# A change to a kernel

A Trainium2 kernel in Tile for eight cores. Each change is traced through the code before it is run; then its result is given, and at the end why.

## The inputs

From the reference program:

~~~python
kernel_name = 'mk_macaron_d1_jaxref_r8_3621d6'
_drawn_inputs = setup_float32
def setup_float32(seed: int=0):
    np.random.seed(seed)
    _w = jnp.asarray
    def _L0_attn_setup():
        import jax, jax.numpy as jnp
        import numpy as np
        B, N, DE, H, DH = (2, 128, 128, 16, 64)
        DK = H * DH
        MIN_EXP = -30.0
        EPS = 0.0001
        key = jax.random.key(0)
        ks = jax.random.split(key, 8)
        def g(i, shape, sc=1.0):
            return jax.random.normal(ks[i], shape, jnp.float32) * sc
        freqs = 10000.0 ** (-np.arange(DH // 2, dtype=np.float64) / (DH // 2))
        omega = jnp.asarray(np.tile(freqs[None, :], (H, 1)), jnp.float32)
        return {'x': g(0, (B, N, DE)), 'Wq': g(1, (DE, 2 * DK), 1.0 / np.sqrt(DE)), 'Wk': g(2, (DE, 2 * DK), 1.0 / np.sqrt(DE)), 'Wv': g(3, (DE, 2 * DK), 1.0 / np.sqrt(DE)), 'Wo': g(4, (2 * DK, DE), 1.0 / np.sqrt(2 * DK)), 'omega': omega, 'mu_raw': g(5, (H,)) - 2.0, 'sigma_raw': g(6, (H,)), 'eta_raw': jnp.ones((H,), jnp.float32), 'gamma_raw': jnp.ones((H,), jnp.float32), 'tau': jnp.ones((H,), jnp.float32), 'nu_raw': jnp.ones((H,), jnp.float32) * 4.0}
    _L0_attn_in = _L0_attn_setup()
    def _L0_ffn_setup():
        import jax, jax.numpy as jnp
        import numpy as np
        B, S, D = (4, 256, 128)
        E, K = (8, 2)
        H = 176
        key = jax.random.key(0)
        kx, kr, k1, k2, k3 = jax.random.split(key, 5)
        s = 0.02
        return {'x': jax.random.normal(kx, (B, S, D), dtype=jnp.float32), 'w_router': jax.random.normal(kr, (E, D), dtype=jnp.float32) * s, 'w1': jax.random.normal(k1, (E, D, H), dtype=jnp.float32) * s, 'w2': jax.random.normal(k2, (E, H, D), dtype=jnp.float32) * s, 'w3': jax.random.normal(k3, (E, D, H), dtype=jnp.float32) * s}
    _L0_ffn_in = _L0_ffn_setup()
    _d = {'L0_attn_x': _L0_attn_in['x'], 'L0_attn_Wq': _L0_attn_in['Wq'], 'L0_attn_Wk': _L0_attn_in['Wk'], 'L0_attn_Wv': _L0_attn_in['Wv'], 'L0_attn_Wo': _L0_attn_in['Wo'], 'L0_attn_omega': _L0_attn_in['omega'], 'L0_attn_mu_raw': _L0_attn_in['mu_raw'], 'L0_attn_sigma_raw': _L0_attn_in['sigma_raw'], 'L0_attn_eta_raw': _L0_attn_in['eta_raw'], 'L0_attn_gamma_raw': _L0_attn_in['gamma_raw'], 'L0_attn_tau': _L0_attn_in['tau'], 'L0_attn_nu_raw': _L0_attn_in['nu_raw'], 'L0_ffn_w_router': _L0_ffn_in['w_router'], 'L0_ffn_w1': _L0_ffn_in['w1'], 'L0_ffn_w2': _L0_ffn_in['w2'], 'L0_ffn_w3': _L0_ffn_in['w3']}
    _x0 = _d['L0_attn_x']
    _d['L0_attn_x'] = jax.random.normal(jax.random.fold_in(jax.random.key(0), 1), (8, 512, 128), dtype=_x0.dtype)
    del _x0
    return _d
def setup_float32(seed=0):
    import zlib
    import numpy as np
    out = dict(_drawn_inputs(seed))
    spreads = {'L0_attn_eta_raw': (1.0, 0.6),
     'L0_attn_gamma_raw': (1.0, 0.6),
     'L0_attn_tau': (1.0, 0.2),
     'L0_attn_nu_raw': (4.0, 0.6)}
    factors = {'L0_ffn_w_router': 8.0, 'L0_ffn_w1': 8.0, 'L0_ffn_w2': 8.0, 'L0_ffn_w3': 8.0}
    for name, (base, spread) in spreads.items():
        noise = np.random.default_rng([zlib.crc32(name.encode()), seed]).standard_normal(out[name].shape)
        drawn = base * np.exp(spread * noise) if base else spread * noise
        out[name] = jnp.asarray(drawn.astype(out[name].dtype))
    for name, factor in factors.items():
        out[name] = (out[name] * factor).astype(out[name].dtype)
    return out
def setup_inputs():
    return {k: jnp.asarray(v).astype(jnp.bfloat16) for k, v in setup_float32(0).items()}
~~~

## The kernel

This version passes the check below. Lines that stand in the diff are not repeated here, as marked.

~~~python
import math
import concourse.bass as bass
import concourse.tile as tile
from concourse import mybir
A = mybir.ActivationFunctionType
O = mybir.AluOpType
F32, BF, F32R, I32 = mybir.dt.float32, mybir.dt.bfloat16, mybir.dt.float32r, mybir.dt.int32
GROUPS = [list(range(8))]
C8 = ("core_a", "core_b", "hbm")
NG = 4
MAGIC = 12582912.0
TWO_PI = 2.0 * math.pi
PI_HI = 6.28125
PI_LO = TWO_PI - PI_HI
def input_shard_spec():
    spec = {"L0_attn_x": (None, C8, None), "L0_attn_omega": (C8, None)}
    for n in ("mu_raw", "sigma_raw", "eta_raw", "gamma_raw", "tau", "nu_raw"):
        spec["L0_attn_" + n] = (C8,)
    return spec
def kernel(tc, ins, outs):
    nc = tc.nc
    V, S, P, T = nc.vector, nc.scalar, nc.gpsimd, nc.tensor
# ... lines 23 to 32 stand in the diff
        pm = es.enter_context(tc.tile_pool(name="pm", bufs=2, space=bass.MemoryType.PSUM))
        py = es.enter_context(tc.tile_pool(name="py", bufs=1, space=bass.MemoryType.PSUM))
        def mmt(shape, dtype=F32, name="mm"):
            return pm.tile(shape, dtype, name=name, tag="mm")
        xb = cst.tile([128, NG, 128], BF, name="xb")
        xflat = x[:, :, :].rearrange("(g b) f d -> (b f) g d", g=NG)
        for g in range(NG):
# ... lines 40 to 51 stand in the diff
        w1 = cst.tile([128, 8, 176], BF, name="w1")
# ... lines 53 to 59 stand in the diff
        wkk = cst.tile([128, 2, 128], BF, name="wkk")
        wv = cst.tile([128, 2, 128], BF, name="wv")
        wo = cst.tile([128, 2, 128], BF, name="wo")
        for t, n in ((wq, "Wq"), (wkk, "Wk"), (wv, "Wv")):
            nc.sync.dma_start(out=t[:], in_=ins["L0_attn_" + n][:, :].rearrange("d (c k) -> d c k", c=2)[:, :, bass.ds(pid * 128, 128)])
        nc.sync.dma_start(out=wo[:], in_=ins["L0_attn_Wo"][:, :].rearrange("(c k) d -> k c d", c=2)[bass.ds(pid * 128, 128), :, :])
        identf = cst.tile([128, 128], F32, name="identf")
        identb = cst.tile([128, 128], BF, name="identb")
        P.memset(identf[:], 0.0)
        P.affine_select(out=identf[:], in_=identf[:], pattern=[[-1, 128]], compare_op=O.not_equal, fill=1.0, base=0, channel_multiplier=1)
        V.tensor_copy(identb[:], identf[:])
        mask = cst.tile([128, 128], F32, name="mask")
        P.memset(mask[:], 0.0)
        P.affine_select(out=mask[:], in_=mask[:], pattern=[[-1, 128]], compare_op=O.is_ge, fill=-1e20, base=0, channel_multiplier=1)
        sel = cst.tile([128, 2, 2], BF, name="sel")
        V.memset(sel[:], 0.0)
# ... lines 76 to 91 stand in the diff
        S.activation(em[:], pf[:, 0, :], A.Exp, scale=-1.0)
        V.tensor_scalar(em[:], em[:], 1.0, None, O.add)
        mu = cst.tile([128, 2], F32, name="mu")
        V.reciprocal(mu[:], em[:])
        V.tensor_scalar(mu[:], mu[:], 1e-4, None, O.add)
        sp = cst.tile([128, 4, 2], F32, name="sp")
        ab = cst.tile([128, 4, 2], F32, name="ab")
        S.activation(ab[:], pf[:, 1:5, :], A.Abs)
        S.activation(ab[:], ab[:], A.Exp, scale=-1.0)
        S.activation(ab[:], ab[:], A.Ln, bias=1.0)
        V.scalar_tensor_tensor(out=sp[:], in0=pf[:, 1:5, :], scalar=0.0, in1=ab[:], op0=O.max, op1=O.add)
        rmu = cst.tile([128, 2], F32, name="rmu")
        V.reciprocal(rmu[:], mu[:])
        nA = cst.tile([128, 2], F32, name="nA")
        V.scalar_tensor_tensor(out=nA[:], in0=sp[:, 0, :], scalar=-0.5, in1=rmu[:], op0=O.mult, op1=O.mult)
        AB = cst.tile([128, 2], F32, name="AB")
        V.tensor_tensor(out=AB[:], in0=sp[:, 1, :], in1=sp[:, 2, :], op=O.add)
        V.tensor_tensor(out=AB[:], in0=AB[:], in1=nA[:], op=O.subtract)
        nlnu = cst.tile([128, 2], F32, name="nlnu")
        S.activation(nlnu[:], sp[:, 3, :], A.Ln)
        V.tensor_scalar(nlnu[:], nlnu[:], -1.0, None, O.mult)
        coef = cst.tile([128, 2], F32, name="coef")
        V.tensor_scalar(coef[:], sp[:, 3, :], 64.0, -0.5, O.add, O.mult)
        V.tensor_tensor(out=coef[:], in0=coef[:], in1=pf[:, 5, :], op=O.mult)
        cz = cst.tile([128, 2], F32, name="cz")
        V.tensor_scalar(cz[:], coef[:], 0.0, -1e-12, O.is_equal, O.mult)
        V.tensor_tensor(out=coef[:], in0=coef[:], in1=cz[:], op=O.add)
        rc = cst.tile([128, 2], F32, name="rc")
        V.reciprocal(rc[:], coef[:])
        rc32 = cst.tile([128, 2], F32, name="rc32")
        V.tensor_scalar(rc32[:], rc[:], -32.0, None, O.mult)
        nmu = cst.tile([128, 2], F32, name="nmu")
        V.tensor_scalar(nmu[:], mu[:], -1.0, None, O.mult)
# ... lines 125 to 134 stand in the diff
            e2 = wk1.tile([128, 512], F32, name="e2")
            S.activation(e2[:], cl[:, 0, :], A.Exp, scale=2.0)
            lv = wk1.tile([128, 512], F32, name="lv")
            S.activation(lv[:], e2[:], A.Ln, scale=nA[:, hs], bias=AB[:, hs])
# ... lines 139 to 254 stand in the diff
                for j, (w, scl) in enumerate(((wq, 1.0), (wkk, -2.0))):
# ... lines 256 to 262 stand in the diff
                    J = 2 * half + k
                    T.matmul(p1[:, 256 * k : 256 * k + 256], xt[:, 128 * J : 128 * J + 128], M[:])
# ... lines 265 to 270 stand in the diff
                    for c in range(2):
# ... lines 272 to 277 stand in the diff
                    P.tensor_tensor(
                        out=DG[:, h, j, :, :],
                        in0=identf[:].unsqueeze(1).to_broadcast([128, 4, 128]),
# ... lines 281 to 350 stand in the diff
~~~

## The check

Each version is built for the chip and then run in the instruction-level simulator with its race detector on. The run must end, and the outputs must be finite and agree with the reference within bounds. A version can fail by a data race, a semaphore race, a deadlock, NaN or inf, wrong values, a read of memory that it has not written, or a refusal by the build. The simulator fills memory that was never written with NaN and refuses most reads of bytes that still belong to an earlier tile. Tile gives a tile its slot at its first write; tiles of one tag take their slots in the order in which the code first writes them, while other ready work may be reordered; a deadlock over slots is found when the kernel is built.

## Change 1, to the kernel above

~~~diff
--- before.py
+++ after.py
@@ -23,10 +23,13 @@
     out = outs[0]
     x = ins["L0_attn_x"]
     from contextlib import ExitStack
+    ACT = mybir.EngineType.Activation
     with ExitStack() as es:
+        es.enter_context(tc.manual_schedule(engines={ACT}))
         cst = es.enter_context(tc.tile_pool(name="cst", bufs=1))
         wk = es.enter_context(tc.tile_pool(name="wk", bufs=2))
         wk1 = es.enter_context(tc.tile_pool(name="wk1", bufs=1))
+        fw = es.enter_context(tc.tile_pool(name="fw", bufs=1))
         wk3 = es.enter_context(tc.tile_pool(name="wk3", bufs=3))
         px = es.enter_context(tc.tile_pool(name="px", bufs=3, space=bass.MemoryType.PSUM))
         pt = es.enter_context(tc.tile_pool(name="pt", bufs=2, space=bass.MemoryType.PSUM))
@@ -40,12 +43,12 @@
             nc.sync.dma_start(out=xb[:, g, :], in_=x[2 * g : 2 * g + 2, :, :].rearrange("b f d -> (b f) d"))
         prm = cst.tile([128, 6, 2], BF, name="prm")
         for k, n in enumerate(("mu_raw", "sigma_raw", "eta_raw", "gamma_raw", "nu_raw", "tau")):
-            nc.scalar.dma_start(out=prm[:, k, :], in_=ins["L0_attn_" + n][:].unsqueeze(0).to_broadcast([128, 2]))
+            nc.sync.dma_start(out=prm[:, k, :], in_=ins["L0_attn_" + n][:].unsqueeze(0).to_broadcast([128, 2]))
         omb = cst.tile([128, 1], BF, name="omb")
         om_d = ins["L0_attn_omega"]
         for h in range(2):
             for s in range(2):
-                nc.scalar.dma_start(out=omb[64 * h + 32 * s : 64 * h + 32 * s + 32, 0:1], in_=om_d[h, :].unsqueeze(1))
+                nc.sync.dma_start(out=omb[64 * h + 32 * s : 64 * h + 32 * s + 32, 0:1], in_=om_d[h, :].unsqueeze(1))
         wrT_b = cst.tile([128, 8], BF, name="wrT_b")
         wr_b = cst.tile([8, 128], BF, name="wr_b")
         nc.sync.dma_start(out=wr_b[:], in_=ins["L0_ffn_w_router"][:, :])
@@ -53,7 +56,7 @@
         w3 = cst.tile([128, 8, 176], BF, name="w3")
         w2 = cst.tile([128, 11, 128], BF, name="w2")
         nc.sync.dma_start(out=w1[:], in_=ins["L0_ffn_w1"][:, :, :].rearrange("e d h -> d e h"))
-        nc.scalar.dma_start(out=w3[:], in_=ins["L0_ffn_w3"][:, :, :].rearrange("e d h -> d e h"))
+        nc.sync.dma_start(out=w3[:], in_=ins["L0_ffn_w3"][:, :, :].rearrange("e d h -> d e h"))
         nc.sync.dma_start(out=w2[:], in_=ins["L0_ffn_w2"][:, :, :].rearrange("e h d -> (e h) d").rearrange("(c p) d -> p c d", p=128))
         pid = nc.sync.partition_id()
         wq = cst.tile([128, 2, 128], BF, name="wq")
@@ -76,16 +79,140 @@
         for h in range(2):
             V.memset(sel[64 * h : 64 * h + 64, 0, h : h + 1], 1.0)
             V.memset(sel[64 * h : 64 * h + 64, 1, h : h + 1], 0.25)
-        io = cst.tile([128, 3, 512], I32, name="io")
+        io = wk.tile([128, 3, 512], I32, name="io", tag="DG")
         P.iota(io[:, 0, :], pattern=[[-1, 512]], base=384, channel_multiplier=1)
         P.iota(io[:, 1, :], pattern=[[1, 512]], base=0, channel_multiplier=-1)
         P.iota(io[:, 2, :], pattern=[[1, 512]], base=0, channel_multiplier=0)
-        dtf = cst.tile([128, 3, 512], F32, name="dtf")
-        S.activation(dtf[:], io[:], A.Abs)
+        dtf = wk.tile([128, 3, 512], F32, name="dtf", tag="DG")
         ps = mmt([128, 8], BF)
         T.transpose(ps[:], wr_b[:], identb[0:8, 0:8])
         wrT = cst.tile([128, 8], F32, name="wrT")
         V.tensor_copy(wrT[:], ps[:])
+        eps = cst.tile([128, 1], F32, name="eps")
+        V.memset(eps[:], 1e-5)
+        mhalf = cst.tile([128, 1], F32, name="mhalf")
+        V.memset(mhalf[:], -0.5)
+        ebase = cst.tile([128, 8], F32, name="ebase")
+        V.memset(ebase[:], math.e)
+        def layernorm(src, dst):
+            st = wk.tile([128, 6], F32, name="ln_st")
+            mv = wk.tile([128, 2], F32, name="ln_mv")
+            V.bn_stats(out=st[:], in_=src)
+            V.bn_aggr(out=mv[:], in_=st[:])
+            rs = wk.tile([128, 1], F32, name="ln_rs")
+            V.tensor_scalar(rs[:], mv[:, 1:2], 1e-5, None, O.add)
+            P.tensor_tensor(out=rs[:], in0=rs[:], in1=mhalf[:], op=O.pow)
+            V.tensor_scalar(dst, src, mv[:, 0:1], rs[:], O.subtract, O.mult)
+        def ffn_route(src, xdt, pool_exp, tag):
+            xn = wk.tile([128, 128], F32, name="f_xn")
+            layernorm(src, xn[:])
+            pT = mmt([128, 128])
+            T.transpose(pT[:], xn[:], identf[:])
+            xTf = wk.tile([128, 128], F32, name="f_xTf")
+            xTb = fw.tile([128, 128], xdt, name="f_xTb" + tag)
+            V.tensor_copy(xTf[:], pT[:])
+            V.tensor_copy(xTb[:], pT[:])
+            pl = mmt([128, 8])
+            T.matmul(pl[:], xTf[:], wrT[:])
+            lg = wk.tile([128, 8], F32, name="f_lg")
+            V.tensor_copy(lg[:], pl[:])
+            top = wk.tile([128, 8], F32, name="f_top")
+            V.max(top[:], lg[:])
+            ex = wk.tile([128, 8], F32, name="f_ex")
+            sm = wk.tile([128, 1], F32, name="f_sm")
+            if pool_exp:
+                df = wk.tile([128, 8], F32, name="f_df")
+                V.tensor_scalar(df[:], lg[:], top[:, 0:1], None, O.subtract)
+                P.tensor_tensor(out=ex[:], in0=ebase[:], in1=df[:], op=O.pow)
+                V.reduce_sum(out=sm[:], in_=ex[:], axis=mybir.AxisListType.X)
+            else:
+                nm = wk.tile([128, 1], F32, name="f_nm")
+                V.tensor_scalar(nm[:], top[:, 0:1], -1.0, None, O.mult)
+                S.activation(ex[:], lg[:], A.Exp, bias=nm[:], accum_out=sm[:])
+            V.reciprocal(sm[:], sm[:])
+            gt = fw.tile([128, 8], F32, name="f_gt" + tag)
+            V.scalar_tensor_tensor(out=gt[:], in0=lg[:], scalar=top[:, 1:2], in1=ex[:], op0=O.is_ge, op1=O.mult)
+            V.tensor_scalar(gt[:], gt[:], sm[:], 0.5, O.mult, O.mult)
+            return xTb, gt
+        def ffn_experts(src, xTb, gt, wa, wb, dst):
+            hg = wk.tile([128, 1408], BF, name="f_hg")
+            for c in range(4):
+                pg = mmt([128, 352])
+                T.matmul(pg[:], xTb[:], wa[:, 2 * c : 2 * c + 2, :].rearrange("p e h -> p (e h)"))
+                sg = wk.tile([128, 352], F32, name="f_sg")
+                S.activation(sg[:], pg[:], A.Silu)
+                pu = mmt([128, 352])
+                T.matmul(pu[:], xTb[:], wb[:, 2 * c : 2 * c + 2, :].rearrange("p e h -> p (e h)"))
+                for e in range(2):
+                    V.scalar_tensor_tensor(
+                        out=hg[:, 352 * c + 176 * e : 352 * c + 176 * e + 176],
+                        in0=pu[:, 176 * e : 176 * e + 176],
+                        scalar=gt[:, 2 * c + e : 2 * c + e + 1],
+                        in1=sg[:, 176 * e : 176 * e + 176],
+                        op0=O.mult,
+                        op1=O.mult,
+                    )
+            hT = wk.tile([128, 11, 128], BF, name="f_hT")
+            for lo, hi in ((0, 8), (8, 11)):
+                ph = mmt([128, 128 * (hi - lo)], BF)
+                for c in range(lo, hi):
+                    T.transpose(ph[:, 128 * (c - lo) : 128 * (c - lo) + 128], hg[:, 128 * c : 128 * c + 128], identb[:])
+                V.tensor_copy(hT[:, lo:hi, :].rearrange("p c t -> p (c t)"), ph[:])
+            po = mmt([128, 128])
+            for c in range(11):
+                T.matmul(po[:], hT[:, c, :], w2[:, c, :], start=(c == 0), stop=(c == 10))
+            V.tensor_tensor(out=dst, in0=po[:], in1=src, op=O.add)
+        def exchange(dst, src, **pat):
+            with tc.collective(replica_groups=GROUPS, shared_outs=[dst], sems=1) as cc:
+                inc = cc.remote_dma_broadcast_einops(dst, src, remote_sem=cc.sems[0], **pat)
+                cc.wait_inc(cc.sems[0], inc, acquire=[dst])
+        w1r = cst.tile([128, 8, 176], F32R, name="w1r")
+        w3r = cst.tile([128, 8, 176], F32R, name="w3r")
+        S.copy(w1r[:], w1[:])
+        S.copy(w3r[:], w3[:])
+        x1 = cst.tile([128, NG, 128], F32, name="x1")
+        xT = [cst.tile([128, 2, 8, 64], BF, name=f"xT{g}") for g in range(NG)]
+        S.preload_act_table_set("natural_log_exp_and_others")
+        routed = [ffn_route(xb[:, g, :], F32R, False, str(g)) for g in range(NG)]
+        S.preload_act_table_set("silu_and_others")
+        for g in range(NG):
+            ffn_experts(xb[:, g, :], *routed[g], w1r, w3r, x1[:, g, :])
+            xn = wk.tile([128, 128], BF, name="a_xn")
+            layernorm(x1[:, g, :], xn[:])
+            pT = mmt([128, 128], BF)
+            T.transpose(pT[:], xn[:], identb[:])
+            mine = wk.tile([128, 2, 64], BF, name="a_mine")
+            V.tensor_copy(mine[:].rearrange("p b f -> p (b f)"), pT[:])
+            exchange(xT[g][:], mine[:], repeat="R p b f -> S p b R f")
+        S.activation(dtf[:], io[:], A.Abs)
+        M = cst.tile([128, 256], BF, name="M")
+        psv = mmt([128, 256], BF)
+        for c in range(2):
+            T.transpose(psv[:, 128 * c : 128 * c + 128], wv[:, c, :], identb[:])
+        wvT = cst.tile([128, 2, 128], BF, name="wvT")
+        V.tensor_copy(wvT[:].rearrange("p c d -> p (c d)"), psv[:])
+        psM = [mmt([128, 128]) for _ in range(2)]
+        for h in range(2):
+            r = slice(64 * h, 64 * h + 64)
+            for c in range(2):
+                T.matmul(psM[h][:], wvT[r, c, :], wo[r, c, :], start=(c == 0), stop=(c == 1))
+            V.tensor_copy(M[:, 128 * h : 128 * h + 128], psM[h][:])
+        om = cst.tile([128, 1], F32, name="om")
+        V.tensor_copy(om[:], omb[:])
+        for h in range(2):
+            V.tensor_scalar(om[64 * h + 32 : 64 * h + 64, :], om[64 * h + 32 : 64 * h + 64, :], -1.0, None, O.mult)
+        CS = cst.tile([128, 2, 512], BF, name="CS")
+        ang = wk1.tile([128, 2, 512], F32, name="ang", tag="M1")
+        rn = wk1.tile([128, 2, 512], F32, name="rn", tag="M2")
+        V.tensor_scalar(ang[:, 1, :], dtf[:, 2, :], om[:], None, O.mult)
+        V.tensor_scalar(ang[:, 0, :], dtf[:, 2, :], om[:], math.pi / 2, O.mult, O.add)
+        V.tensor_scalar(rn[:], ang[:], 1.0 / TWO_PI, MAGIC, O.mult, O.add)
+        V.tensor_scalar(rn[:], rn[:], -MAGIC, None, O.add)
+        V.scalar_tensor_tensor(out=ang[:], in0=rn[:], scalar=-PI_HI, in1=ang[:], op0=O.mult, op1=O.add)
+        V.scalar_tensor_tensor(out=ang[:], in0=rn[:], scalar=-PI_LO, in1=ang[:], op0=O.mult, op1=O.add)
+        V.tensor_scalar(ang[:], ang[:], 3.1415925, -3.1415925, O.min, O.max)
+        S.activation(CS[:], ang[:], A.Sin)
+        S.preload_act_table_set("natural_log_exp_and_others")
         pf = cst.tile([128, 6, 2], F32, name="pf")
         V.tensor_copy(pf[:], prm[:])
         em = cst.tile([128, 2], F32, name="em")
@@ -125,10 +252,11 @@
         EK = cst.tile([128, 2, 512], F32R, name="EK")
         EI = cst.tile([128, 2, 512], F32R, name="EI")
         RT = cst.tile([128, 2, 512], F32, name="RT")
+        RA = cst.tile([128, 2, 512], F32, name="RA")
         TT = cst.tile([128, 2, 512], F32, name="TT")
         for h in range(2):
             hs = slice(h, h + 1)
-            cl = wk1.tile([128, 2, 512], F32, name="cl")
+            cl = wk1.tile([128, 2, 512], F32, name="cl", tag="SQ")
             V.tensor_scalar(cl[:], dtf[:, 0:2, :], nmu[:, hs], -30.0, O.mult, O.max)
             S.activation(EK[:, h, :], cl[:, 1, :], A.Exp)
             S.activation(EI[:, h, :], cl[:, 0, :], A.Exp, scale=-1.0)
@@ -139,116 +267,12 @@
             V.tensor_tensor(out=e2[:], in0=cl[:, 0, :], in1=lv[:], op=O.subtract)
             S.activation(RT[:, h, :], e2[:], A.Exp, bias=nlnu[:, hs])
             V.tensor_scalar(TT[:, h, :], lv[:], rc32[:, hs], None, O.mult)
+            V.tensor_copy(RA[:, h, 0:128], RT[:, h, 384:512])
+            V.tensor_copy(RA[:, h, 128:512], RT[:, h, 128:512])
             V.scalar_tensor_tensor(out=TT[:, h, 384:512], in0=mask[:], scalar=rc[:, hs], in1=TT[:, h, 384:512], op0=O.mult, op1=O.add)
-        om = cst.tile([128, 1], F32, name="om")
-        V.tensor_copy(om[:], omb[:])
-        for h in range(2):
-            V.tensor_scalar(om[64 * h + 32 : 64 * h + 64, :], om[64 * h + 32 : 64 * h + 64, :], -1.0, None, O.mult)
-        CS = cst.tile([128, 2, 512], BF, name="CS")
-        ang = cst.tile([128, 2, 512], F32, name="ang")
-        rn = cst.tile([128, 2, 512], F32, name="rn")
-        V.tensor_scalar(ang[:, 1, :], dtf[:, 2, :], om[:], None, O.mult)
-        V.tensor_scalar(ang[:, 0, :], dtf[:, 2, :], om[:], math.pi / 2, O.mult, O.add)
-        V.tensor_scalar(rn[:], ang[:], 1.0 / TWO_PI, MAGIC, O.mult, O.add)
-        V.tensor_scalar(rn[:], rn[:], -MAGIC, None, O.add)
-        V.scalar_tensor_tensor(out=ang[:], in0=rn[:], scalar=-PI_HI, in1=ang[:], op0=O.mult, op1=O.add)
-        V.scalar_tensor_tensor(out=ang[:], in0=rn[:], scalar=-PI_LO, in1=ang[:], op0=O.mult, op1=O.add)
-        V.tensor_scalar(ang[:], ang[:], 3.1415925, -3.1415925, O.min, O.max)
-        S.activation(CS[:], ang[:], A.Sin)
-        M = cst.tile([128, 256], BF, name="M")
-        psv = mmt([128, 256], BF)
-        for c in range(2):
-            T.transpose(psv[:, 128 * c : 128 * c + 128], wv[:, c, :], identb[:])
-        wvT = cst.tile([128, 2, 128], BF, name="wvT")
-        V.tensor_copy(wvT[:].rearrange("p c d -> p (c d)"), psv[:])
-        psM = [mmt([128, 128]) for _ in range(2)]
-        for h in range(2):
-            r = slice(64 * h, 64 * h + 64)
-            for c in range(2):
-                T.matmul(psM[h][:], wvT[r, c, :], wo[r, c, :], start=(c == 0), stop=(c == 1))
-            V.tensor_copy(M[:, 128 * h : 128 * h + 128], psM[h][:])
-        eps = cst.tile([128, 1], F32, name="eps")
-        V.memset(eps[:], 1e-5)
-        mhalf = cst.tile([128, 1], F32, name="mhalf")
-        V.memset(mhalf[:], -0.5)
-        def layernorm(src, dst):
-            st = wk.tile([128, 6], F32, name="ln_st")
-            mv = wk.tile([128, 2], F32, name="ln_mv")
-            V.bn_stats(out=st[:], in_=src)
-            V.bn_aggr(out=mv[:], in_=st[:])
-            rs = wk.tile([128, 1], F32, name="ln_rs")
-            V.tensor_scalar(rs[:], mv[:, 1:2], 1e-5, None, O.add)
-            P.tensor_tensor(out=rs[:], in0=rs[:], in1=mhalf[:], op=O.pow)
-            V.tensor_scalar(dst, src, mv[:, 0:1], rs[:], O.subtract, O.mult)
-        def ffn(src, dst):
-            xn = wk.tile([128, 128], F32, name="f_xn")
-            layernorm(src, xn[:])
-            pT = mmt([128, 128])
-            T.transpose(pT[:], xn[:], identf[:])
-            xTf = wk.tile([128, 128], F32, name="f_xTf")
-            xTb = wk.tile([128, 128], BF, name="f_xTb")
-            S.copy(xTf[:], pT[:])
-            V.tensor_copy(xTb[:], pT[:])
-            pl = mmt([128, 8])
-            T.matmul(pl[:], xTf[:], wrT[:])
-            lg = wk.tile([128, 8], F32, name="f_lg")
-            V.tensor_copy(lg[:], pl[:])
-            top = wk.tile([128, 8], F32, name="f_top")
-            V.max(top[:], lg[:])
-            nm = wk.tile([128, 1], F32, name="f_nm")
-            V.tensor_scalar(nm[:], top[:, 0:1], -1.0, None, O.mult)
-            ex = wk.tile([128, 8], F32, name="f_ex")
-            sm = wk.tile([128, 1], F32, name="f_sm")
-            S.activation(ex[:], lg[:], A.Exp, bias=nm[:], accum_out=sm[:])
-            V.reciprocal(sm[:], sm[:])
-            gt = wk.tile([128, 8], F32, name="f_gt")
-            V.scalar_tensor_tensor(out=gt[:], in0=lg[:], scalar=top[:, 1:2], in1=ex[:], op0=O.is_ge, op1=O.mult)
-            V.tensor_scalar(gt[:], gt[:], sm[:], 0.5, O.mult, O.mult)
-            hg = wk.tile([128, 1408], BF, name="f_hg")
-            for c in range(4):
-                pg = mmt([128, 352])
-                T.matmul(pg[:], xTb[:], w1[:, 2 * c : 2 * c + 2, :].rearrange("p e h -> p (e h)"))
-                sg = wk.tile([128, 352], BF, name="f_sg")
-                S.activation(sg[:], pg[:], A.Silu)
-                pu = mmt([128, 352])
-                T.matmul(pu[:], xTb[:], w3[:, 2 * c : 2 * c + 2, :].rearrange("p e h -> p (e h)"))
-                for e in range(2):
-                    V.scalar_tensor_tensor(
-                        out=hg[:, 352 * c + 176 * e : 352 * c + 176 * e + 176],
-                        in0=pu[:, 176 * e : 176 * e + 176],
-                        scalar=gt[:, 2 * c + e : 2 * c + e + 1],
-                        in1=sg[:, 176 * e : 176 * e + 176],
-                        op0=O.mult,
-                        op1=O.mult,
-                    )
-            hT = wk.tile([128, 11, 128], BF, name="f_hT")
-            for lo, hi in ((0, 8), (8, 11)):
-                ph = mmt([128, 128 * (hi - lo)], BF)
-                for c in range(lo, hi):
-                    T.transpose(ph[:, 128 * (c - lo) : 128 * (c - lo) + 128], hg[:, 128 * c : 128 * c + 128], identb[:])
-                V.tensor_copy(hT[:, lo:hi, :].rearrange("p c t -> p (c t)"), ph[:])
-            po = mmt([128, 128])
-            for c in range(11):
-                T.matmul(po[:], hT[:, c, :], w2[:, c, :], start=(c == 0), stop=(c == 10))
-            V.tensor_tensor(out=dst, in0=po[:], in1=src, op=O.add)
-        def exchange(dst, src, **pat):
-            with tc.collective(replica_groups=GROUPS, shared_outs=[dst], sems=1) as cc:
-                inc = cc.remote_dma_broadcast_einops(dst, src, remote_sem=cc.sems[0], **pat)
-                cc.wait_inc(cc.sems[0], inc, acquire=[dst])
-        x1 = cst.tile([128, NG, 128], F32, name="x1")
-        xT = [cst.tile([128, 2, 8, 64], BF, name=f"xT{g}") for g in range(NG)]
-        for g in range(NG):
-            xf = wk.tile([128, 128], F32, name="xf")
-            V.tensor_copy(xf[:], xb[:, g, :])
-            ffn(xf[:], x1[:, g, :])
-            xn = wk.tile([128, 128], BF, name="a_xn")
-            layernorm(x1[:, g, :], xn[:])
-            pT = mmt([128, 128], BF)
-            T.transpose(pT[:], xn[:], identb[:])
-            mine = wk.tile([128, 2, 64], BF, name="a_mine")
-            V.tensor_copy(mine[:].rearrange("p b f -> p (b f)"), pT[:])
-            exchange(xT[g][:], mine[:], repeat="R p b f -> S p b R f")
-        def attention(b, ysrc):
+        prepped = {}
+        OFF = [0, 1024, 128, 512]
+        def prep_a(b):
             xt = xT[b // 2][:, b % 2, :, :].rearrange("p r f -> p (r f)")
             QK = wk.tile([128, 2, 2, 512], BF, name="QK")
             for c in range(2):
@@ -256,7 +280,7 @@
                     p1 = mmt([128, 512])
                     T.matmul(p1[:], w[:, c, :], xt)
                     S.activation(QK[:, c, j, :], p1[:], A.Copy, scale=scl)
-            Vp = wk.tile([128, 4, 256], BF, name="Vp")
+            Vp = wk3.tile([128, 4, 256], BF, name="Vp")
             for half in range(2):
                 p1 = mmt([128, 512])
                 for k in range(2):
@@ -265,6 +289,9 @@
                 S.copy(Vp[:, 2 * half : 2 * half + 2, :].rearrange("p j m -> p (j m)"), p1[:])
             SQ = wk1.tile([128, 2, 2, 512], BF, name="SQ")
             P.tensor_tensor(out=SQ[:], in0=QK[:], in1=QK[:], op=O.mult)
+            prepped[b] = [QK, Vp, SQ]
+        def prep_b(b):
+            QK, Vp, SQ = prepped[b]
             pn = mmt([128, 2, 4, 2])
             for j in range(2):
                 for I in range(4):
@@ -272,6 +299,14 @@
                         T.matmul(pn[:, j, I, :], SQ[:, c, j, 128 * I : 128 * I + 128], sel[:, j, :], start=(c == 0), stop=(c == 1))
             nrm = wk.tile([128, 2, 4, 2], F32, name="nrm")
             V.tensor_copy(nrm[:], pn[:])
+            M1 = wk1.tile([128, 2, 2, 512], BF, name="M1")
+            M2 = wk1.tile([128, 2, 2, 512], BF, name="M2")
+            RO = wk.tile([128, 2, 2, 512], BF, name="RO")
+            f4 = "p c j t -> p (c j) t"
+            V.tensor_tensor(out=M1[:].rearrange(f4), in0=QK[:].rearrange(f4), in1=CS[:, 0, :].unsqueeze(1).to_broadcast([128, 4, 512]), op=O.mult)
+            V.tensor_tensor(out=M2[:].rearrange(f4), in0=QK[:].rearrange(f4), in1=CS[:, 1, :].unsqueeze(1).to_broadcast([128, 4, 512]), op=O.mult)
+            V.tensor_tensor(out=RO[:, 0], in0=M1[:, 0], in1=M2[:, 1], op=O.subtract)
+            V.tensor_tensor(out=RO[:, 1], in0=M1[:, 1], in1=M2[:, 0], op=O.add)
             DG = wk.tile([128, 2, 2, 4, 128], F32R, name="DG")
             for h in range(2):
                 for j in range(2):
@@ -281,70 +316,116 @@
                         in1=nrm[:, j, :, h].unsqueeze(2).to_broadcast([128, 4, 128]),
                         op=O.mult,
                     )
-            M1 = wk1.tile([128, 2, 2, 512], BF, name="M1")
-            M2 = wk1.tile([128, 2, 2, 512], BF, name="M2")
-            RO = wk.tile([128, 2, 2, 512], BF, name="RO")
-            f4 = "p c j t -> p (c j) t"
-            V.tensor_tensor(out=M1[:].rearrange(f4), in0=QK[:].rearrange(f4), in1=CS[:, 0, :].unsqueeze(1).to_broadcast([128, 4, 512]), op=O.mult)
-            V.tensor_tensor(out=M2[:].rearrange(f4), in0=QK[:].rearrange(f4), in1=CS[:, 1, :].unsqueeze(1).to_broadcast([128, 4, 512]), op=O.mult)
-            V.tensor_tensor(out=RO[:, 0], in0=M1[:, 0], in1=M2[:, 1], op=O.subtract)
-            V.tensor_tensor(out=RO[:, 1], in0=M1[:, 1], in1=M2[:, 0], op=O.add)
-            yp = py.tile([128, 512], F32, name="yp")
-            for h in range(2):
-                hp = slice(64 * h, 64 * h + 64)
-                off = [0, 128, 384, 768]
-                L = wk.tile([128, 1280], F32, name="L")
-                banks = [px.tile([128, 512], F32, name="xp", tag="xp") for _ in range(3)]
-                place = [(0, 0), (0, 128), (1, 0), (2, 0)]
-                for I in range(4):
+            prepped[b] = (RO, Vp, DG)
+        st = {}
+        ysrc = [cst.tile([128, 2, 8, 64], BF, name=f"ysrc{g}") for g in range(NG)]
+        yrcv = [cst.tile([128, 8, 2, 64], BF, name=f"yrcv{g}") for g in range(NG)]
+        def scores(u):
+            b, h = divmod(u, 2)
+            RO, Vp, DG = prepped[b]
+            hp = slice(64 * h, 64 * h + 64)
+            L = wk.tile([128, 1280], F32, name="L")
+            for rows, o0 in (((0, 2), 0), ((3,), 512), ((1,), 1024)):
+                bk = px.tile([128, 512], F32, name="xp", tag="xp")
+                w = 0
+                for I in rows:
                     n = 128 * (I + 1)
-                    bk, o = place[I]
-                    X = banks[bk][:, o : o + n]
+                    X = bk[:, w : w + n]
+                    w += n
                     T.matmul(X, DG[:, h, 0, I, :], EI[:, h, 512 - n : 512], start=True, stop=False, skip_group_check=True)
                     for c in range(2):
                         T.matmul(X, RO[hp, c, 0, 128 * I : 128 * I + 128], RO[hp, c, 1, 0:n], start=False, stop=False, skip_group_check=True)
                     for J in range(I + 1):
                         d = I - J
                         T.matmul(X[:, 128 * J : 128 * J + 128], EK[:, h, 128 * d : 128 * d + 128], DG[:, h, 1, J, :], start=False, stop=(J == I), skip_group_check=True)
-                    V.scalar_tensor_tensor(out=L[:, off[I] : off[I] + n], in0=X, scalar=0.0, in1=RT[:, h, 512 - n : 512], op0=O.max, op1=O.mult)
-                S.activation(L[:], L[:], A.Ln, bias=1.0)
-                mx = wk.tile([128, 4], F32, name="mx")
-                G = wk.tile([128, 1280], F32, name="G")
-                for I in range(4):
-                    n = 128 * (I + 1)
-                    V.tensor_tensor_reduce(out=G[:, off[I] : off[I] + n], in0=L[:, off[I] : off[I] + n], in1=TT[:, h, 512 - n : 512], scale=coef[:, h : h + 1], scalar=-3.0e38, op0=O.add, op1=O.max, accum_out=mx[:, I : I + 1])
-                V.tensor_scalar(mx[:], mx[:], -1.0, None, O.mult)
-                Pb = wk.tile([128, 1280], BF, name="Pb")
-                sm = wk.tile([128, 4], F32, name="sm")
-                for I in range(4):
-                    n = 128 * (I + 1)
-                    S.activation(Pb[:, off[I] : off[I] + n], G[:, off[I] : off[I] + n], A.Exp, bias=mx[:, I : I + 1], accum_out=sm[:, I : I + 1])
-                V.reciprocal(sm[:], sm[:])
-                DR = wk.tile([128, 4, 128], BF, name="DR")
-                P.tensor_tensor(out=DR[:], in0=identf[:].unsqueeze(1).to_broadcast([128, 4, 128]), in1=sm[:].unsqueeze(2).to_broadcast([128, 4, 128]), op=O.mult)
-                for J in range(4):
-                    n = 512 - 128 * J
-                    pp = pt.tile([128, 512], F32, name="pp", tag="pp")
+                tab = RA[:, h, :] if len(rows) == 2 else RT[:, h, 512 - w : 512]
+                V.scalar_tensor_tensor(out=L[:, o0 : o0 + w], in0=bk[:, 0:w], scalar=0.0, in1=tab, op0=O.max, op1=O.mult)
+            st[u] = L
+        def logs(u):
+            S.activation(st[u][:], st[u][:], A.Ln, bias=1.0)
+        def soft(u):
+            b, h = divmod(u, 2)
+            L = st[u]
+            mx = wk.tile([128, 4], F32, name="mx")
+            G = wk.tile([128, 1280], F32, name="G")
+            for I in (3, 2, 1, 0):
+                n = 128 * (I + 1)
+                sl = slice(OFF[I], OFF[I] + n)
+                V.tensor_tensor_reduce(out=G[:, sl], in0=L[:, sl], in1=TT[:, h, 512 - n : 512], scale=coef[:, h : h + 1], scalar=-3.0e38, op0=O.add, op1=O.max, accum_out=mx[:, I : I + 1])
+            V.tensor_scalar(mx[:], mx[:], -1.0, None, O.mult)
+            Pb = wk.tile([128, 1280], BF, name="Pb")
+            sm = wk.tile([128, 4], F32, name="sm")
+            for I in (3, 2, 1, 0):
+                n = 128 * (I + 1)
+                sl = slice(OFF[I], OFF[I] + n)
+                S.activation(Pb[:, sl], G[:, sl], A.Exp, bias=mx[:, I : I + 1], accum_out=sm[:, I : I + 1])
+            V.reciprocal(sm[:], sm[:])
+            DR = wk.tile([128, 4, 128], BF, name="DR")
+            P.tensor_tensor(out=DR[:], in0=identf[:].unsqueeze(1).to_broadcast([128, 4, 128]), in1=sm[:].unsqueeze(2).to_broadcast([128, 4, 128]), op=O.mult)
+            st[u] = (Pb, DR)
+        yps = {}
+        def values(u):
+            b, h = divmod(u, 2)
+            Vp = prepped[b][1]
+            Pb, DR = st.pop(u)
+            if h == 0:
+                yps[b] = py.tile([128, 512], F32, name="yp")
+            yp = yps[b]
+            PTs = {}
+            for Js in ((0,), (1, 3), (2,)):
+                pp = pt.tile([128, 512], F32, name="pp", tag="pp")
+                PT = wk3.tile([128, 512], BF, name="PT")
+                w = 0
+                for J in Js:
+                    PTs[J] = PT[:, w : w + 512 - 128 * J]
                     for I in range(J, 4):
-                        T.matmul(pp[:, 128 * (I - J) : 128 * (I - J) + 128], Pb[:, off[I] + 128 * J : off[I] + 128 * J + 128], DR[:, I, :])
-                    PT = wk3.tile([128, 512], BF, name="PT")
-                    S.copy(PT[:, 0:n], pp[:, 0:n])
-                    T.matmul(yp[:, 128 * J : 512], Vp[:, J, 128 * h : 128 * h + 128], PT[:, 0:n], start=(h == 0 and J == 0), stop=(h == 1 and J == 3), skip_group_check=True)
-            V.tensor_copy(ysrc, yp[:])
-        for g in range(NG):
-            ysrc = cst.tile([128, 2, 8, 64], BF, name=f"ysrc{g}")
-            yrcv = cst.tile([128, 8, 2, 64], BF, name=f"yrcv{g}")
-            for bb in range(2):
-                attention(2 * g + bb, ysrc[:, bb, :, :].rearrange("p r f -> p (r f)"))
-            exchange(yrcv[:], ysrc[:], rearrange="R p b S f -> S p R b f")
+                        T.matmul(pp[:, w : w + 128], Pb[:, OFF[I] + 128 * J : OFF[I] + 128 * J + 128], DR[:, I, :])
+                        w += 128
+                S.copy(PT[:, 0:w], pp[:, 0:w])
+                for J in Js:
+                    T.matmul(yp[:, 128 * J : 512], Vp[:, J, 128 * h : 128 * h + 128], PTs[J], start=(h == 0 and J == 0), stop=(h == 1 and J == 2), skip_group_check=True)
+            if h == 1:
+                g, bb = divmod(b, 2)
+                V.tensor_copy(ysrc[g][:, bb, :, :].rearrange("p r f -> p (r f)"), yp[:])
+                if bb == 1:
+                    exchange(yrcv[g][:], ysrc[g][:], rearrange="R p b S f -> S p R b f")
+        x2 = cst.tile([128, NG, 128], F32, name="x2")
+        routed2 = {}
+        def second_route(g):
             pr = mmt([128, 128])
             for r in range(8):
-                T.matmul(pr[:], yrcv[:, r].rearrange("p b f -> p (b f)"), identb[:], start=(r == 0), stop=(r == 7))
-            x2 = wk.tile([128, 128], F32, name="x2")
-            V.tensor_tensor(out=x2[:], in0=pr[:], in1=x1[:, g, :], op=O.add)
+                T.matmul(pr[:], yrcv[g][:, r].rearrange("p b f -> p (b f)"), identb[:], start=(r == 0), stop=(r == 7))
+            V.tensor_tensor(out=x2[:, g, :], in0=pr[:], in1=x1[:, g, :], op=O.add)
+            routed2[g] = ffn_route(x2[:, g, :], BF, True, str(g))
+        def second_experts(g):
             ob = wk.tile([128, 128], BF, name="ob")
-            ffn(x2[:], ob[:])
+            ffn_experts(x2[:, g, :], *routed2[g], w1, w3, ob[:])
             og = cst.tile([128, 8, 128], BF, name=f"og{g}")
             exchange(og[:], ob[:], repeat="R p f -> S p R f")
             for bb in range(2):
                 nc.sync.dma_start(out=out[2 * g + bb, :, :].rearrange("(r f) d -> f r d", f=64), in_=og[64 * bb : 64 * bb + 64, :, :])
+        NU = 16
+        prep_a(0)
+        prep_b(0)
+        for u in range(NU + 2):
+            if u < NU:
+                scores(u)
+            if u >= 2:
+                values(u - 2)
+            if u < NU:
+                logs(u)
+            if 1 <= u <= NU:
+                soft(u - 1)
+            nb = u // 2 + 1
+            if nb < 8:
+                if u % 2 == 0:
+                    prep_a(nb)
+                else:
+                    prep_b(nb)
+            if u >= 6 and u % 4 == 3 and u < NU + 1:
+                second_route((u - 7) // 4)
+        S.preload_act_table_set("silu_and_others")
+        for g in range(3):
+            second_experts(g)
+        second_route(3)
+        second_experts(3)
~~~

### Trace

1. The hunks, in order.
 - Head: ACT enters `tc.manual_schedule(engines={ACT})`; new pool `fw`, bufs=1.
 - `prm`, `omb`, `w3` loads move from `nc.scalar` to `nc.sync`.
 - `io` and `dtf` move to `wk` under tag "DG" (2 slots). FFN setup moves up and splits into `ffn_route` and `ffn_experts`. New: `w1r`, `w3r` (F32R), `ebase`, table preloads. The `Abs`, `M` and `CS` work comes after the first FFN; `ang`, `rn` use tags "M1", "M2".
 - `RA` is new; `cl` takes tag "SQ".
 - `attention` is split into `prep_a`, `prep_b`, `scores`, `logs`, `soft`, `values`; `Vp` moves to `wk3`; rows are packed by `OFF`.
 - Second FFN: `x2` in `cst`, routing with a Pool pow, and a loop of 18 trips.

2. Does a fixed ACT order close a cycle with a slot? If every tile's slot predecessor has its last use earlier in the program text, text order is itself a valid completion order. The ring of each tag therefore decides, and the next steps walk them.

3. Tag "DG", two slots: `io` (6144 B), `dtf` (6144 B), DG(0), DG(1), ... (8192 B each). `io` is last read by `S.activation(dtf[:], io[:], A.Abs)`, before `prep_b(0)`. `dtf` is last read by the `cl` line for h=1, also before `prep_b(0)`. DG(b) is last read by `scores(2b+1)`. DG(2) is written at u=3 and reuses DG(0), last read at u=1. DG(7) at u=13 reuses DG(5), last read in `scores(11)`. The ring closes.

4. Tags "M1", "M2", "SQ", one slot each. `ang` and `rn` are 2*512*4 = 4096 B; M1 and M2 are 2*2*512*2 = 4096 B. The last read of `ang` is the `Sin` into `CS`, before `prep_b(0)`. Both `cl` tiles are consumed in the table loop before `prep_a(0)` writes SQ. SQ(1) is written at u=0, after `prep_b(0)` read SQ(0); SQ(2) at u=2, after `prep_b(1)` at u=1. No later reader remains.

5. The attention rings. RO(2) at u=3 reuses RO(0), last read in `scores(1)`. QK(b) is last read in `prep_b(b)`. Vp has three slots: Vp(3) at u=4 reuses Vp(0), last read in `values(1)` at u=3; Vp(7) at u=12 reuses Vp(4), last read in `values(9)` at u=11. With two slots Vp(2) at u=2 would have needed Vp(0) too early, so in this order a third slot, here by the move to `wk3`, is required and suffices. L(u+2) comes after `soft(u)` at trip u+1. Pb(u-1) at trip u reuses Pb(u-3), read by `values(u-3)` at trip u-1. The same holds for DR.

6. Dictionary life of `st`. At u=2, `values(0)` pops the pair that `soft(0)` stored at u=1. At u=16, `scores` is skipped, `values(14)` and `soft(15)` run; at u=17 only `values(15)` runs. `layernorm` has its own local `st`, so the outer dictionary is not overwritten. `prep_b(7)` runs at u=13, before `scores(14)`.

7. PSUM slots: px 3, pt 2, pm 2, py 1 make 8 banks. In `ffn_experts`, `pg` and `pu` hold the two "mm" slots; the next `pg` waits for the Silu, the next `pu` for the two products. `psM[0]` follows `psv`, whose copy to `wvT` is earlier. yp(b) begins in `values(2b)`, and the copy to `ysrc` ends in `values(2b+1)`, before yp(b+1). No two live "mm" tiles need a third slot.

8. Row packing: do the offsets agree? Rows (0,2) at o0=0 give I=0 at 0..127 and I=2 at 128..511; row 3 is at 512..1023; row 1 at 1024..1279. `OFF = [0, 1024, 128, 512]` matches. For the packed pair `RA[0:128]` is RT[384:512], the n=128 window, and `RA[128:512]` is RT[128:512], the n=384 window. For row 1 the table is RT[256:512], width 256. All 1280 columns of L are written before `logs` reads `L[:]`.

9. Could the second `start=True` in a packed bank destroy row 0? Row 0 ends its group at J=0 before row 2 starts. The Trainium skill's PSUM page says the first matmul of a group clears bits over the bank, not data, and TensorE completes in order. Row 0 gets no later matmul, so its sums stand.

10. `values` with Js (0,), (1,3), (2,): for (1,3), J=1 fills pp 0..383 and J=3 fills 384..511; `PTs[1]` is PT[0:384] and `PTs[3]` is PT[384:512]. J=2 fills 256 columns. `PTs[J]` is set before w advances. In yp the first matmul is h=0, J=0 over all 512 columns with start; the last issued is h=1, J=2, which carries stop. J=3 before J=2 only reorders a sum. The copied width `w` is 512, 512 and 256, all written.

11. F32R in the first FFN. `xTb` is written as F32R by a Vector copy, `w1r` and `w3r` by `S.copy`, so both operands of `pg` and `pu` have one dtype, with N=352 inside a bank. DG with EI already makes such a pair. The second route passes BF with BF `w1`, `w3`. The names "f_xTb0" and "f_gt0" recur in `fw`; the first holders end in the first `ffn_experts(0)`, and all four first-pass pairs have distinct names.

12. Other operands. `xb` in bf16 goes to bn_stats, tensor_scalar and the residual add; Vector converts inputs to fp32, and one PSUM input is used in that add. Pool pow reads `ebase`, `df` and writes `ex`, all SBUF. Since e^df with df <= 0 is at most 1 and the top term is 1, the sum from `reduce_sum` is positive and finite. `ebase` and `mhalf` are set before the first route.

13. Exchanges: `ysrc[g]` is complete at unit 4g+3, trip 4g+5. `second_route(g)` runs at u = 7, 11, 15 for g = 0, 1, 2, and for g=3 after the loop, whose exchange is at u=17. Each `xT`, `yrcv`, `og` has its own `cst` tile, so no peer writes reused bytes. Each exchange opens its own collective with one semaphore, as text order is equal on all cores.

14. Activation tables: exp in routing, then Silu, then Sin, then Ln and Exp. The ScalarE page names a set with both exp and ln, and says a load is normally placed before every activation that needs one. Whether the "silu_and_others" set holds Sin the Trainium skill does not say; a missing one would cost a load under that rule.

15. Space: added are w1r and w3r 11264, fw tiles about 2.2 KB, x2 net 1024, RA 4096, Vp 2048, f_sg 704. Removed are io and dtf 12288, ang and rn 8192, cl 4096, xf 1024, the old xTb 512. The sum shrinks by several KiB.

16. Weighing: no slot ring closes on itself, every packed offset agrees, and new names have a writer before the first read. The riskiest new access is Vp across three live batches, closed by `Vp = wk3.tile([128, 4, 256], BF, name="Vp")`. What remains is unseen builder behaviour for manual scheduling and table preloads. The forecast is a pass.

Verdict before the run: it passes the check (chance of passing: 87 in 100).

### Result

The version passed the check.

## Why change 1 passed

A near version deadlocked:

~~~text
concourse.bass_interp.DeadlockException: Deadlock detected!
Tile Vp_1018 (needed by I-1022, InstTensorCopy from kernel.py::289) is waiting for a slot of tag 'Vp' (without tag= or offset=, a tile's tag is its name) of pool 'wk' (bufs=2); all of that tag's slots are held by Vp_762, Vp_847.
Tile pp_1075 (needed by I-1077, InstMatmult from kernel.py::382) is waiting for a slot of tag 'pp' (without tag= or offset=, a tile's tag is its name) of pool 'pt' (bufs=2); all of that tag's slots are held by pp_1058, pp_1066.
[cut]
~~~

From that version to this one:

~~~diff
--- before.py
+++ after.py
@@ -281,5 +281,5 @@
                     T.matmul(p1[:], w[:, c, :], xt)
                     S.activation(QK[:, c, j, :], p1[:], A.Copy, scale=scl)
-            Vp = wk.tile([128, 4, 256], BF, name="Vp")
+            Vp = wk3.tile([128, 4, 256], BF, name="Vp")
             for half in range(2):
                 p1 = mmt([128, 512])
~~~

The easiest place to break is the life of `Vp`. The loop calls `prep_a(nb)` two or more trips ahead, while `values(u - 2)` still reads older batches. Vp(2) is written at u=2, but Vp(0) is last read by `values(1)` at u=3. `Vp = wk3.tile([128, 4, 256], BF, name="Vp")` gives three slots: Vp(2) takes a free one, Vp(3) at u=4 follows `values(1)`, and Vp(7) at u=12 follows `values(9)` at u=11, Vp(4)'s last reader.

The near version differs only in `wk` there, with bufs=2. Its message shows Vp_1018 waiting while Vp_762 and Vp_847 hold both slots: by the order of their numbers, batches 2, 0 and 1. The waiting InstTensorCopy is `S.copy(Vp[...])`, which is line 289 in the diff of change 1. Under `tc.manual_schedule(engines={ACT})` ACT keeps text order, so that copy stands before the `S.copy(PT[:, 0:w], pp[:, 0:w])` of `values(1)`, which frees pp slots. Hence pp_1075 waits on pp_1058 and pp_1066. Their numbers follow that of Vp(2), so all three belong to `values(1)`; its matmuls cannot finish, and Vp(0) is never released.

The rule comes from the code and the message: with a fixed engine order, the last use of a tile's slot predecessor must not depend on an instruction that stands later in that order than the tile's first write. Here that last use is a matmul on TensorE, and it needs the later ACT copy into `PT`. The message and the code's pool sizes show it; no skill page is needed.

The trace in hindsight. The forecast was right. Step 5 decided it: it placed Vp(2) at u=2 and Vp(0)'s last read at u=3, and said that in this order a third slot, here by the move to `wk3`, is "required and suffices": the near version's message confirms the first, the pass the second. Step 15 is false at "f_sg 704": the tile goes from BF to F32 in `wk` with two buffers, so it adds 352 * 2 * 2 = 1408 B. The total still shrinks, by about 4 KB. Step 14 left open whether "silu_and_others" holds Sin, and step 16 left the builder's handling of manual scheduling and preloads; the pass settles that this build and simulator accept both, not the chip's table contents.

To carry over. When one engine's order is fixed by hand and work is pipelined across batches, list for each tag the trip that writes a tile and the trip of its slot predecessor's last read. Count the slots from batches alive at once, here three for `Vp`.
